# A change to a kernel

A Trainium2 kernel in raw Bass. Each change is traced through the code before it is run; then its result is given, and at the end why.

## The inputs

The reference program's inputs, by name, type and shape:

~~~text
x: float32 [3125, 128]
src: int32 [50000]
dst: int32 [50000]
edge_type_64: int32 [50000]
edge_weight1: float32 [50000, 1]
L0_gnn_W_in: float32 [128, 64]
L0_gnn_b_in: float32 [64]
L0_gnn_W_out: float32 [64, 128]
L0_gnn_b_out: float32 [128]
L1_gnn_weight: float32 [16, 128, 128]
L1_gnn_w_comp: float32 [64, 16]
L1_gnn_h_bias: float32 [128]
L1_gnn_loop_weight: float32 [128, 128]
~~~

## The kernel

This version passes the check below. Parts that the changes do not touch are left out, as marked.

~~~python
import itertools
from contextlib import ExitStack
import numpy as np
import concourse.bass as bass
from concourse import mybir
F32 = mybir.dt.float32
BF16 = mybir.dt.bfloat16
I32 = mybir.dt.int32
I16 = mybir.dt.int16
U16 = mybir.dt.uint16
ALU = mybir.AluOpType
ACT = mybir.ActivationFunctionType
AX = mybir.AxisListType
ds = bass.ds
P = 128
N = 3125
E = 50000
FEAT = 128
HID = 64
BASES = 16
TYPES = 64
LAYERS = 3
EPS = 1e-5
NG = -(-N // P)
NPAD = NG * P
NT = -(-E // P)
TAIL = E - (NT - 1) * P
TC = -(-NT // P)
WIN = 16
WPG = P // WIN
STAGES = WPG // 2
NW = NG * WPG
HI = P // WIN
LO = NPAD // HI
S = NT + NW - 1
U = 10
TURNS = S // U
HALF = S // 2
# ... lines 39 to 44 stand in the diff
FREE_SHIFT, FREE_MASK = 12, 0xFF
LAST_SHIFT = 20
ROW = 4
FAR = 4095
FIELDS = 5
# ... lines 50 to 55 stand in the diff
HU = U // 2
BANK_BITS = 3
GRING = 64
GSTEP = 4
BATCH = 5
STARTS = (0, 5, 10, 15, 19, 23, NG)
NB = len(STARTS) - 1
SIZES = tuple(hi - lo for lo, hi in zip(STARTS, STARTS[1:]))
assert all(n % 2 == 0 or n == BATCH for n in SIZES)
PC0 = 12
CT_TURNS = -(-NT // CCH)
H_TURNS = -(-NG // 4)
PART = 3 * HID
BASE = 10
MASK = (1 << BASE) - 1
BLOCK = 256
# ... lines 72 to 78 stand in the diff
assert N * DIV < 1 << 24 and all(n * DIV >> DIV_SHIFT == n // LO for n in range(N))
class Turn:
    def __init__(self, engine, name, top):
        self.engine, self.name, self.top = engine, name, top
# ... lines 83 to 104 left out
        return self.total, self.engine.snap(self.total, donate=True, min_val=1, max_val=self.top)
# ... lines 106 to 109 left out
def build(nc, x, src, dst, etype, norm, W_in, b_in, W_out, b_out, weight, w_comp, h_bias, loop_w, out):
    assert TURNS * U == S
    ctx = ExitStack()
    with ctx:
        def sb(name, shape, dt):
            return ctx.enter_context(nc.sbuf_tensor(name, shape, dt))
        def sem(name):
            return ctx.enter_context(nc.semaphore(name))
# ... lines 118 to 121 left out
        CT = sb("CT", [P, NG, NPAD], BF16)
        u0 = sb("u0", [P, NG, PART], BF16)
        ohbuf = sb("ohbuf", [P, U * (P + LO)], BF16)
        acc = sb("acc", [P, NG, HID], F32)
        stage = sb("stage", [P, WPG, LO], BF16)
        keys = sb("keys", [P, 2 * S], F32)
        key2, loP = keys[:, 0:S].bitcast(I16), keys[:, S:2 * S]
        tab_count = sb("tab_count", [1, TURNS, ROW], I32)
        tab_end = sb("tab_end", [1, NW // 2], I32)
        dlP = sb("dlP", [P, S], F32)
        src_col = sb("src_col", [P, NT], I32)
        iota16 = sb("iota16", [P, LO], I16)
        ident = sb("ident", [P, P], F32)
        ones_bf = sb("ones_bf", [P, P], BF16)
        zeros = sb("zeros", [P, LO], F32)
        dis = sb("dis", [P, NG], F32)
        small = sb("small", [P, 5, NG], F32)
        typ = sb("typ", [P, 1], F32)
        norm_col = sb("norm_col", [P, NT + 1], F32)
# ... lines 141 to 144 left out
        tab_sum = sb("tab_sum", [1, TURNS, 2], I32)
        tab_pair = sb("tab_pair", [1, TURNS], I32)
        tab_back = sb("tab_back", [1, NW // 2], I32)
        tab_tile = sb("tab_tile", [1, NT], U16)
        weights = sb("weights", [1, 2, U], F32)
# ... lines 150 to 156 left out
        ps = ctx.enter_context(nc.psum_tensor("ps", [P, 8, 512], F32))
# ... lines 158 to 160 left out
        at = [0]
# ... lines 162 to 171 left out
        at = [0]
        def carve(n):
            at[0] += n
            assert at[0] <= late.shape[1]
            return late[:, at[0] - n:at[0]]
        dst_i = carve(TC * P).bitcast(I32).rearrange("p (c e) -> p c e", c=TC)
        src_i = carve(TC * P).bitcast(I32).rearrange("p (c e) -> p c e", c=TC)
        norm_f = carve(TC * P).rearrange("p (c e) -> p c e", c=TC)
        src_f = carve(TC * P).rearrange("p (c e) -> p c e", c=TC)
        type_i = carve(TC * P).bitcast(I32).rearrange("p (c e) -> p c e", c=TC)
        type_b = carve(TC * P // 2).bitcast(BF16).rearrange("p (c e) -> p c e", c=TC)
        dl_i = carve(TC * P).bitcast(I32).rearrange("p (c e) -> p c e", c=TC)
        w16_i = carve(TC * P).bitcast(I32).rearrange("p (c e) -> p c e", c=TC)
        hi_i = carve(TC * P).bitcast(I32).rearrange("p (c e) -> p c e", c=TC)
        lo_i = carve(TC * P).bitcast(I32).rearrange("p (c e) -> p c e", c=TC)
# ... lines 187 to 197 stand in the diff
        tidx_i = carve(TC).bitcast(I32)
        tidx = carve(TC)
        wf_i = carve(TC).bitcast(I32)
# ... lines 201 to 219 stand in the diff
        at2 = [0]
        def carve2(n):
# ... lines 222 to 242 left out
        ld_type = sem("ld_type")
        types_cut = sem("types_cut")
        types_st = sem("types_st")
        ld_x = sem("ld_x")
        ld_par = sem("ld_par")
        pool_c = sem("pool_c")
        dve_c = sem("dve_c")
        act_c = sem("act_c")
        norm_made = sem("norm_made")
        pe_setup = sem("pe_setup")
        tables_in = sem("tables_in")
# ... lines 254 to 260 stand in the diff
        staged = sem("staged")
        ct_in = [sem(f"ct_in{r}") for r in range(STAGES)]
# ... lines 263 to 265 left out
        coef_cp = sem("coef_cp")
# ... lines 267 to 309 left out
        def _(sp):
# ... lines 311 to 321 left out
            sp.dma_start(x_sb[:, 0:NG - 1, :], x[0:(NG - 1) * P].rearrange("(g p) f -> p g f", p=P)).then_inc(ld_x, 16)
            sp.dma_start(x_sb[0:N - (NG - 1) * P, NG - 1, :], x[(NG - 1) * P:N]).then_inc(ld_x, 16)
            load_rows(norm_f, norm, ld_norm)
            load_rows(type_i, etype, ld_type)
            sp.dma_start(win_sb[:], W_in).then_inc(ld_par, 16)
            sp.dma_start(bin_sb[:], b_in.unsqueeze(0).broadcast_to([P, HID])).then_inc(ld_par, 16)
            for h in range(2):
                sp.dma_start(wc_sb[h:P:2, h, :], w_comp).then_inc(ld_par, 16)
# ... lines 330 to 341 stand in the diff
                sp.dma_start(wout2[h * HID:(h + 1) * HID, h, :], W_out).then_inc(ld_out, 16)
            sp.dma_start(bout, b_out.unsqueeze(0).broadcast_to([P, FEAT])).then_inc(ld_out, 16)
# ... lines 344 to 395 left out
        def _(pool):
# ... lines 397 to 413 left out
            def load_types(c, b):
                lo = c * (CCH * P)
                span = slice(lo, lo + CCH * P) if isinstance(c, int) else ds(lo, CCH * P)
                pool.dma_start(cbuf[:, b, :], types_dram[span].rearrange("(h e) -> h e", h=2).unsqueeze(0)
                               .broadcast_to([TYPES, 2, CHALF])).then_inc(et_in[b], 16)
            def reload_types(c, b):
                pool.wait_ge(coef_mm, c - (HALVES - 1))
                load_types(c, b)
            def store_coefs(c, b):
                pool.wait_ge(coef_cp, c + 1)
                at = c * (CCH * BASES)
                span = slice(at, at + CCH * BASES) if isinstance(c, int) else ds(at, CCH * BASES)
                pool.dma_start(coef_dram[:, span], coef_out[:, b]).then_inc(coef_st[b], 16)
            pool.wait_ge(types_st, 16)
# ... lines 428 to 436 stand in the diff
            for c in range(CT_TURNS - HALVES, CT_TURNS + 1):
                store_coefs(c - 1, (c - 1) % HALVES)
# ... lines 439 to 441 left out
            for b in range(NB):
                pool.wait_ge(x_in[b % 2], 16 * (b // 2 + 1) + (16 if b == NB - 1 else 0))
                rows = x2b[:, b % 2, 0:SIZES[b]]
                pool.tensor_tensor(rows, rows, bout.unsqueeze(1).broadcast_to([P, SIZES[b], FEAT]),
# ... lines 446 to 451 stand in the diff
                pool.indirect_dma_start(out=gring[:, (j + 1) % GRING, :], out_offset=None, in_=h2_dram,
                                        in_offset=bass.IndirectOffsetOnAxis(ap=src_col[:, tile:tile + 1], axis=0)
# ... lines 454 to 456 left out
            for first in range(GRING, NT, GSTEP):
                last = min(first + GSTEP, NT) - 1
                freed = NT - 1 - (last - GRING)
                pool.load(place, tab_tile[0:1, freed:freed + 1])
                pool.wait_ge(pair_in, pool.snap(place, min_val=1, max_val=2 * S))
# ... lines 462 to 465 left out
        def _(dve):
            count = [0]
            def step(ins, wait=True):
                count[0] += 1
                ins.then_inc(dve_c, 1)
                if wait:
                    dve.wait_ge(dve_c, count[0])
# ... lines 473 to 488 left out
            dve.sem_inc(tables_in, 1)
# ... lines 490 to 496 left out
            step(dve.tensor_copy(fields[:, 0], w16_i[:]), False)
            step(dve.tensor_copy(fields[:, 1], dl_i[:]), False)
# ... lines 499 to 507 stand in the diff
            step(dve.memset(end_f[:, 0:1], -1.0), False)
            step(dve.tensor_tensor(end_f[:, 1:], ps[:, 2, 0:NW], iota_s[:, 0:NW], ALU.add), False)
            dve.wait_ge(dve_c, count[0])
            for c in range(TC):
# ... lines 512 to 593 stand in the diff
            def finish_coefs(c, b, stored):
                dve.wait_ge(coef_mm, c + 1)
# ... lines 596 to 598 left out
                dve.tensor_tensor(coef_out[:, b].rearrange("p (h i b) -> p i h b", h=2, b=BASES),
                                  ps[:, COEF_BANK, 0:CCH * BASES].rearrange("p (i h b) -> p i h b", h=2, b=BASES),
                                  norm_col[:, tiles].rearrange("p (h i) -> p i h", h=2).unsqueeze(3)
                                  .broadcast_to([P, CCH // 2, 2, BASES]), ALU.mult).then_inc(coef_cp, 1)
            def onehots(c, phase, loaded=None, stored=None, coefs=True):
                for u in range(U):
                    h = (2 * phase + u // HU) % HALVES
                    s = c * U + u
                    col = slice(s, s + 1) if isinstance(s, int) else ds(s, 1)
                    if u % HU == 0:
                        if not isinstance(s, int) or s >= HALVES * HU:
                            dve.wait_ge(pairs_done, c * U + (u - (HALVES - 1) * HU))
                        cols = slice(s, s + HU) if isinstance(s, int) else ds(s, HU)
                        dve.tensor_tensor(ohA[h][:].rearrange("p u (k e) -> p u k e", e=2),
                                          iota16[:, 0:P].rearrange("p (k e) -> p k e", e=2).unsqueeze(1)
                                          .broadcast_to([P, HU, P // 2, 2]),
                                          key2.rearrange("p (s e) -> p s e", e=2)[:, cols, :].unsqueeze(2)
                                          .broadcast_to([P, HU, P // 2, 2]), ALU.is_equal).then_inc(oh_ready, 1)
                    dve.tensor_scalar(ohB[h][:, u % HU, :], iota16[:], loP[:, col], None, ALU.is_equal).then_inc(oh_ready, 1)
                    if u == COEF_TYPES and loaded is not None:
                        type_rows(c, phase, loaded)
# ... lines 620 to 633 stand in the diff
                            q * 16 + 16 * ((first + j - 1) // HALVES))
            for c in range(CT_TURNS - 2, CT_TURNS + 1):
                onehots(c, c % HALVES, 16 * (c // HALVES + 1) if c < CT_TURNS else None, 16 * ((c - 1) // HALVES))
# ... lines 637 to 680 left out
            for layer in range(LAYERS):
                for b in range(NB):
# ... lines 683 to 693 left out
                    rows = acc[:, STARTS[b]:STARTS[b + 1], :]
# ... lines 695 to 698 left out
                    else:
                        dve.wait_ge(dve_c, count[0])
                        dve.sem_inc(acc_done, 1)
                        if b:
                            between_blocks(b - 1)
# ... lines 704 to 709 stand in the diff
                dve.load(pairs.new_word(), tab_pair[0:1, row])
                counts = [pairs.first()]
# ... lines 712 to 746 left out
        def _(pe):
            pe.wait_ge(pool_c, PC0)
            pe.wait_ge(tables_in, 1)
            for h in range(2):
                for c in range(TC):
                    pe.matmul(ps[:, h, 0:HALF], ones_bf[:], stepM[:, c, h * HALF:(h + 1) * HALF],
                              start=(c == 0), stop=(c == TC - 1))
# ... lines 754 to 802 stand in the diff
            def bank_of(word, place):
                bits = fresh("bank")
# ... lines 805 to 812 left out
            def count_pairs(c, phase, coefs=True):
                pe.load(count_words, tab_count[0:1, slice(c, c + 1) if isinstance(c, int) else ds(c, 1), 0:2]
                        .rearrange("p c i -> p (c i)"))
                for u in range(U):
                    h = (2 * phase + u // HU) % HALVES
                    word = count_words[u // HU]
                    if u % HU == 0:
                        pe.wait_ge(oh_ready, c * (U + 2) + (u // HU + 1) * (HU + 1))
                        free = fresh("free")
                        pe.reg_alu(high_bits, word, FREE_SHIFT, ALU.logical_shift_right)
                        pe.reg_alu(free, high_bits, FREE_MASK, ALU.bitwise_and)
                        pe.wait_ge(slots_free, pe.snap(free, donate=True, min_val=1, max_val=FREE_MASK))
# ... lines 825 to 831 stand in the diff
                            n = 2 * BASES
                            for k in range(PARTS):
                                last = pe.matmul(ps[:, COEF_BANK, i * n:(i + 1) * n], cbuf[:, phase, i * P:(i + 1) * P],
# ... lines 835 to 844 stand in the diff
                for r in range(STAGES):
                    pe.wait_ge(ct_in[r], 32 * (k + 1))
                for m in range(NG):
                    last = pe.matmul(ps[:, 7, m:m + 1], CT[:, k, m * P:(m + 1) * P], ones_bf[:, 0:1],
# ... lines 849 to 856 left out
            for k in range((TURNS - CT_TURNS) * 2, NG):
                last = add_degrees(k)
# ... lines 859 to 925 left out
            for b in range(H_TURNS):
                if b >= 2:
                    pe.wait_ge(h2_copied, b - 1)
                for i in range(min(4, NG - 4 * b)):
                    last = pe.transpose(ps[:, RING + b % 2, i * P:(i + 1) * P], h2[:, 4 * b + i, :], ident[:])
                last.then_inc(h2_turned, 1)
            pe.wait_ge(h2_copied, H_TURNS)
            pe.wait_ge(ld_two, 48)
            def group_output(g):
                half = g % 2
                pe.wait_ge(zcopied, g * WPG + WPG)
                pe.wait_ge(routed, g + 1)
                bank = ps[:, ds(half + RING, 1), 0:P].rearrange("p a n -> p (a n)")
                for b in range(BASES):
# ... lines 940 to 945 stand in the diff
            def sum_pairs(c, between=None):
                n = TURNS - 1 - c if isinstance(c, int) else c * -1 + (TURNS - 1)
# ... lines 948 to 972 left out
            def turn_back(i):
# ... lines 974 to 977 left out
                for g in range(lo, hi):
                    last = pe.transpose(ps[:, 6 + i % 2, (g - lo) * P:(g - lo + 1) * P],
# ... lines 980 to 991 left out
            with pe.Fori(pe.snap(done_reg, min_val=0, max_val=NG - 1), NG) as g:
                group_output(g)
# ... lines 994 to 1016 stand in the diff
                return (word >> BASE) & MASK if j % 2 else word & MASK
            last_ends = [act.alloc_register(f"last_end{i}") for i in range(STAGES)]
            pair_end = act.alloc_register("pair_end")
            def copy_windows(g, phase, first=False):
                act.load(last_ends, tab_end[0:1, slice(0, STAGES) if first else ds(g * STAGES, STAGES)])
                for i in range(STAGES):
                    act.reg_alu(pair_end, last_ends[i], MASK, ALU.bitwise_and)
                    act.wait_ge(pairs_done, act.snap(pair_end, min_val=1, max_val=S))
                    if not first:
                        act.wait_ge(ct_in[i], g * 32)
                    bank = (phase * WPG + 2 * i) % CRING
# ... lines 1028 to 1048 left out
            def make_h2(b):
# ... lines 1050 to 1055 left out
                for i in range(SIZES[b]):
                    g = STARTS[b] + i
                    act.activation(h2b[:, b % 2, i, :], x2b[:, b % 2, i, :], ACT.Relu, bias=small[:, 1, g:g + 1],
                                   scale=small[:, 0, g:g + 1]).then_inc(h2_made, 1)
# ... lines 1060 to 1062 left out
                    make_h2(b - 1)
            make_h2(NB - 1)
            for b in range(H_TURNS):
# ... lines 1066 to 1071 stand in the diff
                first = (NG - 1 - k) * n if isinstance(k, int) else k * -n + (NG - 1) * n
                act.load(wreg, tab_back[0:1, slice(first, first + n) if isinstance(k, int) else ds(first, n)])
                for i in range(WPG):
                    j = WPG - 1 - i
                    bank = -j % RING
                    act.wait_ge(pairs2, window_end(j))
                    act.copy(zsb[:, half, :, j * WIN:(j + 1) * WIN],
                             ps[:, bank, 0:WIN * BASES].rearrange("p (b d) -> p b d", b=BASES)).then_inc(zcopied, 1)
                    act.wait_ge(zcopied, k * WPG + (i + 1))
                    act.copy(ps[:, bank, 0:WIN * BASES], zeros[:, 0:WIN * BASES]).then_inc(slots2, 1)
            def route(k, half):
                act.wait_ge(zgrp, k + 1)
                at = slice((NG - 1 - k) * P, (NG - k) * P) if isinstance(k, int) else ds(k * -P + (NG - 1) * P, P)
# ... lines 1085 to 1096 left out
def norm_stats(dve, step, rows, stats, mv, n):
    for g in range(n):
        step(dve.bn_stats(stats[:, g, :], rows[:, g, :]), g == n - 1)
    for g in range(n):
        step(dve.bn_aggr(mv[:, g, :], stats[:, g, :]), g == n - 1)
    step(dve.tensor_scalar(mv[:, 0:n, 1], mv[:, 0:n, 1], EPS, None, ALU.add))
def norm_scales(dve, step, mv, small, lo, hi):
    step(dve.reciprocal(small[:, 0, lo:hi], small[:, 0, lo:hi]))
    step(dve.scalar_tensor_tensor(small[:, 1, lo:hi], mv[:, lo:hi, 0], -1.0, small[:, 0, lo:hi], ALU.mult, ALU.mult))
# ... lines 1106 to 1121 left out
~~~

## The check

Each version is built for the chip and then run in the instruction-level simulator with its race detector on. The run must end, and the outputs must be finite and agree with the reference within bounds. A version can fail by a data race, a semaphore race, a deadlock, NaN or inf, wrong values, a read of memory that it has not written, or a refusal by the build. The simulator fills memory that was never written with NaN and refuses most reads of bytes that still belong to an earlier tile. The race detector takes semaphore waits and drains, with what follows from them, as order. Queue order serves between TensorE's matmuls and transposes, except in the row-tile case below; on another engine it does not order a compute instruction's write after an earlier compute instruction's read, whatever the distance. It also counts as data races, when nothing orders them, two engines on one PSUM bank and 32-partition quadrant, reads included; two matmuls from different row tiles of one tiling mode into one bank and quadrant; and two Pool instructions in which different Q7 cores both read or both write the same 16 partitions, the cores being counted from each operand's start partition. A wait on an engine's compute instruction covers its earlier compute instructions. Most reads of SBUF or PSUM bytes last written under another tensor's name are refused, padding included.

## Change 1, to the kernel above

~~~diff
--- before.py
+++ after.py
@@ -39,6 +39,9 @@
 RING = 4
 IOTA_BANK = 7
 IDLE_MM = 12
+H_FROM = 2
+STATS_EARLY = 10
+TAIL_TABLES, TAIL_H = 19, 22
 CRING = 6
 COEF_BANK = 6
 SIXTH, SIXTH_SHIFT = 10923, 16
@@ -50,6 +53,7 @@
 CCH = 8
 COEF_MM = 6
 COEF_TYPES, COEF_OUT = 4, 9
+H_AT = 256
 CHALF = CCH * P // 2
 PARTS = 3
 HALVES = 3
@@ -72,7 +76,6 @@
 assert max(S, NW, NT) <= MASK and NW % RING == 0 and RING == 4
 assert all(w * SIXTH >> SIXTH_SHIFT == w // CRING for w in range(NW)) and CRING <= 1 << BANK_BITS
 assert NW + CRING <= FREE_MASK
-AT = 320
 OUT_PARTS = tuple((max(g - 4, 3), g) for g in range(NG, 3, -4)) + ((0, 3),)
 SLOT = 256
 DIV, DIV_SHIFT = 5243, 21
@@ -187,11 +190,8 @@
         odd_i = carve(TC * P).bitcast(I32).rearrange("p (c e) -> p c e", c=TC)
         fields = carve(FIELDS * TC * P // 2).bitcast(BF16).rearrange("p (k c e) -> p k c e", k=FIELDS, c=TC)
         iota_i = carve(S).bitcast(I32)
-        iota_s = carve(S // 2).bitcast(I16)
         stepM = carve(TC * S // 2).bitcast(BF16).rearrange("p (c s) -> p c s", c=TC)
         onT = carve(TC * S // 2).bitcast(BF16).rearrange("p (c s) -> p c s", c=TC)
-        ts_s = carve(S // 2).bitcast(I16)
-        ws_s = carve(S // 2).bitcast(I16)
         bank_s = carve(S // 2).bitcast(I16)
         sixth_i = carve(S).bitcast(I32)
         words = carve(TURNS * 2)
@@ -201,19 +201,28 @@
         wf = carve(TC)
         af = carve(TC)
         endM = carve(TC * NW // 2).bitcast(BF16).rearrange("p (c w) -> p c w", c=TC)
-        end_f = carve(1 + NW)
-        rt_s = carve(S // 2).bitcast(I16)
-        grpM = carve(NG * (TURNS + 1)).rearrange("p (g n) -> p g n", g=NG)
-        grp_f = carve(TURNS + 1)
-        moves = carve(S)
-        bits = carve(TURNS)
-        moved = carve(2 * S).rearrange("p (k s) -> p k s", k=2)
-        turn_f = carve(TURNS + 1)
-        x_sb = carve(NG * FEAT).rearrange("p (g f) -> p g f", g=NG)
-        hT = carve(2 * 4 * P).rearrange("p (b n) -> p b n", b=2)
         stats = carve(NG * 6).rearrange("p (g k) -> p g k", g=NG)
         mv = carve(NG * 2).rearrange("p (g k) -> p g k", g=NG)
         typ_i = carve(1).bitcast(I32)
+        banked = carve(S)
+        at[0] = TAIL_TABLES * NPAD // 2
+        ts_s = carve(S // 2).bitcast(I16)
+        ws_s = carve(S // 2).bitcast(I16)
+        iota_s = carve(S // 2).bitcast(I16)
+        end_f = carve(1 + NW)
+        tile_f = carve(NT)
+        ws_f = carve(S)
+        moves = carve(S)
+        ts_last = carve(TURNS)
+        bits = carve(TURNS)
+        turn_f = carve(TURNS + 1)
+        ends_f = carve(NW // 2)
+        group_f = carve(TURNS)
+        grpM = carve(NG * (TURNS + 1)).rearrange("p (g n) -> p g n", g=NG)
+        grp_f = carve(TURNS + 1)
+        at[0] = TAIL_H * NPAD // 2
+        x_sb = carve(NG * FEAT).rearrange("p (g f) -> p g f", g=NG)
+        hT = carve(4 * P)
         win_sb = carve(HID)
         bin_sb = carve(HID)
         after = CT[:, :, :].rearrange("p g n -> p (g n)").bitcast(F32)
@@ -254,7 +263,16 @@
         htrans = sem("htrans")
         hcopied = sem("hcopied")
         hmul = sem("hmul")
-        setup_over = sem("setup_over")
+        hadded = sem("hadded")
+        src_made = sem("src_made")
+        slots_listed = sem("slots_listed")
+        turned = sem("turned")
+        cols_made = sem("cols_made")
+        sums_read = sem("sums_read")
+        counts_made = sem("counts_made")
+        pool_t = sem("pool_t")
+        parts_made = sem("parts_made")
+        rel_tables = sem("rel_tables")
         slots_free = sem("slots_free")
         oh_ready = sem("oh_ready")
         pairs_done = sem("pairs_done")
@@ -330,12 +348,18 @@
             sp.wait_ge(types_cut, 1)
             sp.dma_start(tiles_view(types_dram, 0, TC), type_b).then_inc(types_st, 16)
             sp.addr_align(BLOCK, offset=0, max_nops=0)
-            with sp.Fori(0, NG) as g:
-                for j in range(WPG):
-                    if j % 2 == 0:
-                        sp.wait_ge(staged, g * STAGES + (j // 2 + 1))
-                    sp.dma_start(CT[WIN * j:WIN * (j + 1), ds(g, 1), :].rearrange("d a (h l) -> d (a h) l", h=HI),
-                                 stage[:, j, :]).then_inc(ct_in[j // 2], 16)
+            def rows_out(first, last):
+                with sp.Fori(first, last) as g:
+                    for j in range(WPG):
+                        if j % 2 == 0:
+                            sp.wait_ge(staged, g * STAGES + (j // 2 + 1))
+                        sp.dma_start(CT[WIN * j:WIN * (j + 1), ds(g, 1), :].rearrange("d a (h l) -> d (a h) l", h=HI),
+                                     stage[:, j, :]).then_inc(ct_in[j // 2], 16)
+            rows_out(0, TAIL_TABLES)
+            sp.wait_ge(rel_tables, 1)
+            rows_out(TAIL_TABLES, TAIL_H)
+            sp.wait_ge(hadded, H_TURNS)
+            rows_out(TAIL_H, NG)
             sp.wait_ge(prop_done, (LAYERS - 1) * NG)
             sp.wait_ge(out_zero, 1)
             for h in range(2):
@@ -428,9 +452,82 @@
             for c in range(HALVES):
                 load_types(c, c)
             reload_types(HALVES, 0)
+            tabled = [0]
+            def step_t(ins, wait=True):
+                tabled[0] += 1
+                ins.then_inc(pool_t, 1)
+                if wait:
+                    pool.wait_ge(pool_t, tabled[0])
+            turn = lambda row: row[0:1, :].rearrange("p (c u) -> p c u", u=U)
+            last_of = lambda row: turn(row)[:, :, U - 1]
+            before = lambda hi: end_f[0:1, 0:NW].rearrange("p (w k) -> p w k", k=2)[:, :, hi]
+            def moves_of_turns():
+                pool.wait_ge(slots_listed, 1)
+                step_t(pool.memset(moves[0:1, 0:1], 0.0), False)
+                step_t(pool.tensor_copy(ts_last[0:1, :], last_of(ts_s)), False)
+                step_t(pool.tensor_copy(ws_f[0:1, :], ws_s[0:1, :]))
+                step_t(pool.tensor_tensor(moves[0:1, 1:S], ws_f[0:1, 1:S], ws_f[0:1, 0:S - 1], ALU.subtract))
+                step_t(pool.tensor_tensor(turn(moves), turn(moves), weights[:, 1].unsqueeze(1).broadcast_to([1, TURNS, U]),
+                                          ALU.mult))
+            def bits_of_turns():
+                step_t(pool.tensor_copy(bits[0:1, :], last_of(moves)))
+                for u in range(U - 1):
+                    step_t(pool.tensor_tensor(bits[0:1, :], bits[0:1, :], turn(moves)[:, :, u], ALU.add))
+            def words_of_turns():
+                step_t(pool.tensor_tensor(turn_f[0:1, 0:TURNS], bits[0:1, :], last_of(ws_f), ALU.subtract))
+                step_t(pool.tensor_scalar(tab_sum[:, :, 0], turn_f[0:1, 0:TURNS], float(NW), None, ALU.add), False)
+                step_t(pool.tensor_tensor(bits[0:1, :], bits[0:1, :], ts_last[0:1, :], ALU.add))
+                step_t(pool.tensor_scalar(tab_pair[:], bits[0:1, :], -1.0, float(NT + ((1 << U - 1) - 1 << BASE)),
+                                          ALU.mult, ALU.add))
+            def ends_of_windows():
+                step_t(pool.tensor_scalar(ends_f[0:1, :], before(1), float(1 << BASE), None, ALU.mult))
+                step_t(pool.tensor_tensor(ends_f[0:1, :], ends_f[0:1, :], before(0), ALU.add))
+                step_t(pool.tensor_scalar(tab_back[:], ends_f[0:1, :], -1.0, float((S - 1) * (MASK + 2)), ALU.mult, ALU.add))
+                step_t(pool.tensor_scalar(turn_f[0:1, :], iota_s[0:1, 0:TURNS + 1], float(U), -1.0, ALU.mult, ALU.add))
+            def groups_begun():
+                starts = end_f[0:1, 0:NW].rearrange("p (g w) -> p g w", w=WPG)[:, :, 0]
+                step_t(pool.tensor_tensor(grpM[0:1], starts.unsqueeze(2).broadcast_to([1, NG, TURNS + 1]),
+                                          turn_f[0:1, :].unsqueeze(1).broadcast_to([1, NG, TURNS + 1]), ALU.subtract))
+                step_t(pool.tensor_scalar(grpM[0:1], grpM[0:1], 0.0, None, ALU.is_ge))
+            def groups_added():
+                n = NG // 2
+                while n:
+                    step_t(pool.tensor_tensor(grpM[0:1, 0:n], grpM[0:1, 0:n], grpM[0:1, n:2 * n], ALU.add))
+                    if n % 2:
+                        step_t(pool.tensor_tensor(grpM[0:1, NG - 1], grpM[0:1, NG - 1], grpM[0:1, n - 1], ALU.add))
+                    n //= 2
+            def words_of_groups():
+                step_t(pool.tensor_copy(grp_f[0:1, :], grpM[0:1, NG - 1]))
+                step_t(pool.tensor_scalar(group_f[0:1, :], grp_f[0:1, 0:TURNS], 32.0, None, ALU.mult))
+                step_t(pool.tensor_tensor(group_f[0:1, :], group_f[0:1, :], grp_f[0:1, 1:TURNS + 1], ALU.add))
+                step_t(pool.tensor_copy(tab_sum[:, :, 1], group_f[0:1, :]))
+            def places_of_tiles():
+                pool.wait_ge(cols_made, 1)
+                step_t(pool.tensor_scalar(tab_tile[:], tile_f[0:1, :], -2.0, 2.0 * S, ALU.mult, ALU.add))
+                pool.sem_inc(rel_tables, 1)
             assert (CT_TURNS - 1 - HALVES) % HALVES == 0
+            peeled = 4 * HALVES
+            for c in range(peeled):
+                reload_types(c + 1 + HALVES, (c + 1) % HALVES)
+                store_coefs(c, c % HALVES)
+                if c == 2:
+                    moves_of_turns()
+                if c == 3:
+                    bits_of_turns()
+                if c == 4:
+                    words_of_turns()
+                if c == 5:
+                    ends_of_windows()
+                if c == 6:
+                    groups_begun()
+                if c == 7:
+                    groups_added()
+                if c == 8:
+                    words_of_groups()
+                if c == 9:
+                    places_of_tiles()
             pool.addr_align(BLOCK, offset=0, max_nops=0)
-            with pool.Fori(0, (CT_TURNS - 1 - HALVES) // HALVES) as q:
+            with pool.Fori(peeled // HALVES, (CT_TURNS - 1 - HALVES) // HALVES) as q:
                 for j in range(HALVES):
                     reload_types(q * HALVES + (j + 1 + HALVES), (j + 1) % HALVES)
                     store_coefs(q * HALVES + j, j)
@@ -446,6 +543,7 @@
                                    ALU.add).then_inc(biased, 1)
             for b in range(2):
                 pool.wait_ge(h2_st[b], 16 * ((NB + 1 - b) // 2))
+            pool.wait_ge(cols_made, 2)
             place = pool.alloc_register("tile_place")
             def gather(j):
                 tile = NT - 1 - j
@@ -499,9 +597,8 @@
             step(dve.tensor_copy(fields[:, 2], hi_i[:]), False)
             step(dve.tensor_tensor(fields[:, 3], lo_i[:], odd_i[:], ALU.subtract), False)
             step(dve.tensor_copy(fields[:, 4], odd_i[:]), False)
-            step(dve.tensor_copy(src_f[:], src_i[:]), False)
-            dve.wait_ge(ld_type, 16 * 3)
-            dve.tensor_copy(type_b[:], type_i[:]).then_inc(types_cut, 1)
+            step(dve.tensor_copy(src_f[:], src_i[:]))
+            dve.sem_inc(src_made, 1)
             dve.wait_ge(pe_setup, 1)
             for h in range(2):
                 step(dve.tensor_scalar(ts_s[:, h * HALF:(h + 1) * HALF], ps[:, h, 0:HALF], -1.0, None, ALU.add), False)
@@ -512,82 +609,60 @@
                 step(dve.tensor_scalar(onT[:, c, :], ts_s[:], tidx[:, c:c + 1], None, ALU.is_equal), False)
             dve.wait_ge(dve_c, count[0])
             dve.sem_inc(tables_in, 1)
-            step(dve.tensor_tensor(ws_s[:], iota_s[:], ts_s[:], ALU.subtract), False)
-            dve.wait_ge(ld_x, 32)
-            norm_stats(dve, step, x_sb, stats, mv, NG)
-            dve.sem_inc(norm_made, 1)
-            dve.wait_ge(act_c, 1)
-            norm_scales(dve, step, mv, small, 0, NG)
-            dve.sem_inc(norm_made, 1)
-            dve.wait_ge(pe_setup, 2)
-            pairs_of = lambda b: ps[:, b:b + 2, 0:HALF]
-            split = lambda row: row.rearrange("p (h s) -> p h s", h=2)
-            step(dve.scalar_tensor_tensor(split(dlP[:]), split(ws_s[:]), float(-WIN), pairs_of(0), ALU.mult, ALU.add))
-            for h in range(2):
-                twice = lambda rows: rows.unsqueeze(2).broadcast_to([P, HALF, 2])
-                step(dve.scalar_tensor_tensor(key2[:, h * S:(h + 1) * S].rearrange("p (s e) -> p s e", e=2),
-                                              twice(dlP[:, h * HALF:(h + 1) * HALF]), float(HI),
-                                              twice(ps[:, 2 + h, 0:HALF]), ALU.mult, ALU.add), False)
-            step(dve.tensor_copy(split(loP), pairs_of(4)), False)
-            step(dve.tensor_copy(src_col[:], ps[:, 6, 0:NT]), False)
-            step(dve.tensor_copy(norm_col[:], ps[:, 7, 0:NT + 1]), False)
-            whole = (TC - 1) * P
-            step(dve.tensor_scalar(tab_tile[:, 0:whole].rearrange("p (c t) -> p c t", t=P), ps[0:1, 0:TC - 1, AT:AT + P],
-                                   -2.0, 2.0 * S, ALU.mult, ALU.add), False)
-            step(dve.tensor_scalar(tab_tile[:, whole:NT], ps[0:1, TC - 1, AT:AT + NT - whole], -2.0, 2.0 * S,
-                                   ALU.mult, ALU.add), False)
-            dve.wait_ge(dve_c, count[0])
-            dve.sem_inc(tables_in, 1)
+            step(dve.tensor_tensor(ws_s[:], iota_s[:], ts_s[:], ALU.subtract))
+            dve.sem_inc(slots_listed, 1)
+            dve.wait_ge(ld_type, 16 * 3)
+            dve.tensor_copy(type_b[:], type_i[:]).then_inc(types_cut, 1)
             turn = lambda row: row[0:1, :].rearrange("p (c u) -> p c u", u=U)
-            turn_at = lambda row, u: turn(row)[:, :, u]
-            pair_of = lambda lo: end_f[0:1, 1:].rearrange("p (w k) -> p w k", k=2)[:, :, lo]
+            halves_of = lambda row: row[0:1, :].rearrange("p (n k) -> p n k", k=HU)
             dve.wait_ge(pool_c, PC0 + 2 * U)
-            step(dve.memset(moves[0:1, 0:1], 0.0), False)
-            step(dve.tensor_tensor(moves[0:1, 1:S], ws_s[0:1, 1:S], ws_s[0:1, 0:S - 1], ALU.subtract))
             step(dve.tensor_scalar(sixth_i[0:1, :], ws_s[0:1, :], float(SIXTH), None, ALU.mult))
             step(dve.tensor_single_scalar(sixth_i[0:1, :], sixth_i[0:1, :], SIXTH_SHIFT, ALU.arith_shift_right))
             step(dve.scalar_tensor_tensor(bank_s[0:1, :], sixth_i[0:1, :], float(-CRING), ws_s[0:1, :], ALU.mult, ALU.add))
-            for k, row in enumerate((bank_s, moves)):
-                step(dve.tensor_tensor(turn(moved[:, k]), turn(row), weights[:, k].unsqueeze(1).broadcast_to([1, TURNS, U]),
-                                       ALU.mult), k == 1)
-            halves_of = lambda row: row[0:1, :].rearrange("p (n k) -> p n k", k=HU)
-            step(dve.tensor_reduce(words[0:1, :], halves_of(moved[:, 0]), AX.X, ALU.add))
+            step(dve.tensor_tensor(turn(banked), turn(bank_s), weights[:, 0].unsqueeze(1).broadcast_to([1, TURNS, U]),
+                                   ALU.mult))
+            step(dve.tensor_reduce(words[0:1, :], halves_of(banked), AX.X, ALU.add))
             step(dve.scalar_tensor_tensor(words[0:1, :], halves_of(ws_s)[:, :, HU - 1], float(1 << FREE_SHIFT), words[0:1, :],
                                           ALU.mult, ALU.add))
             step(dve.tensor_single_scalar(tab_count[:, :, 0:2], words[0:1, :].rearrange("p (c i) -> p c i", i=2),
                                           float(CRING << FREE_SHIFT), ALU.add), False)
-            step(dve.tensor_reduce(bits[0:1, :], turn(moved[:, 1]), AX.X, ALU.add))
-            step(dve.scalar_tensor_tensor(tab_sum[:, :, 0], turn_at(ws_s, U - 1), -1.0, bits[0:1, :], ALU.mult, ALU.add), False)
-            step(dve.scalar_tensor_tensor(tab_pair[:], turn_at(ts_s, U - 1), 1.0, bits[0:1, :], ALU.mult, ALU.add))
-            step(dve.tensor_single_scalar(tab_sum[:, :, 0], tab_sum[:, :, 0], float(NW), ALU.add), False)
-            step(dve.tensor_scalar(tab_pair[:], tab_pair[:], -1.0, float(NT + ((1 << U - 1) - 1 << BASE)), ALU.mult, ALU.add), False)
-            step(dve.tensor_single_scalar(tab_end[:], pair_of(1), 1.0, ALU.add), False)
-            before = lambda hi: end_f[0:1, 0:NW].rearrange("p (w k) -> p w k", k=2)[:, :, hi]
-            step(dve.scalar_tensor_tensor(tab_back[:], before(1), float(1 << BASE), before(0), ALU.mult, ALU.add))
-            step(dve.tensor_scalar(tab_back[:], tab_back[:], -1.0, float((S - 1) * (MASK + 2)), ALU.mult, ALU.add), False)
-            step(dve.tensor_scalar(turn_f[0:1, :], iota_s[0:1, 0:TURNS + 1], float(U), -1.0, ALU.mult, ALU.add))
-            starts = end_f[0:1, 0:NW].rearrange("p (g w) -> p g w", w=WPG)[:, :, 0]
-            step(dve.tensor_tensor(grpM[0:1], starts.unsqueeze(2).broadcast_to([1, NG, TURNS + 1]),
-                                   turn_f[0:1, :].unsqueeze(1).broadcast_to([1, NG, TURNS + 1]), ALU.is_ge))
-            step(dve.tensor_reduce(grp_f[0:1, :], grpM[0:1].rearrange("p g c -> p c g"), AX.X, ALU.add))
-            step(dve.scalar_tensor_tensor(tab_sum[:, :, 1], grp_f[0:1, 0:TURNS], 32.0, grp_f[0:1, 1:TURNS + 1],
-                                          ALU.mult, ALU.add), False)
-            dve.wait_ge(dve_c, count[0])
-            dve.sem_inc(tables_in, 1)
-            def finish_h():
+            step(dve.tensor_single_scalar(tab_end[:], end_f[0:1, 1:].rearrange("p (w k) -> p w k", k=2)[:, :, 1], 1.0, ALU.add))
+            dve.sem_inc(counts_made, 1)
+            pairs_of = lambda b: ps[:, b:b + 2, 0:HALF]
+            split = lambda row: row.rearrange("p (h s) -> p h s", h=2)
+            twice = lambda rows: rows.unsqueeze(2).broadcast_to([P, HALF, 2])
+            def stats_of(groups):
+                for g in groups:
+                    step(dve.bn_stats(stats[:, g, :], x_sb[:, g, :]), False)
+            dve.wait_ge(pe_setup, 2)
+            step(dve.scalar_tensor_tensor(split(dlP[:]), split(ws_s[:]), float(-WIN), pairs_of(0), ALU.mult, ALU.add))
+            dve.wait_ge(pe_setup, 3)
+            for h in range(2):
+                step(dve.scalar_tensor_tensor(key2[:, h * S:(h + 1) * S].rearrange("p (s e) -> p s e", e=2),
+                                              twice(dlP[:, h * HALF:(h + 1) * HALF]), float(HI),
+                                              twice(ps[:, 2 + h, 0:HALF]), ALU.mult, ALU.add), h == 1)
+            dve.sem_inc(sums_read, 1)
+            dve.wait_ge(ld_x, 32)
+            stats_of(range(0, STATS_EARLY))
+            dve.wait_ge(pe_setup, 4)
+            step(dve.tensor_copy(split(loP), pairs_of(4)))
+            dve.sem_inc(sums_read, 1)
+            def finish_stats():
+                stats_of(range(STATS_EARLY, NG))
+                dve.wait_ge(dve_c, count[0])
+                for g in range(NG):
+                    step(dve.bn_aggr(mv[:, g, :], stats[:, g, :]), g == NG - 1)
+                step(dve.tensor_scalar(mv[:, 0:NG, 1], mv[:, 0:NG, 1], EPS, None, ALU.add))
+                dve.sem_inc(norm_made, 1)
                 dve.wait_ge(ld_par, 64)
                 step(dve.tensor_copy(wc_parts[:, 0], wc_sb[:]))
                 step(dve.tensor_tensor(wc_rest[:], wc_sb[:], wc_parts[:, 0], ALU.subtract))
                 step(dve.tensor_copy(wc_parts[:, 1], wc_rest[:]))
                 step(dve.tensor_tensor(wc_parts[:, 2], wc_rest[:], wc_parts[:, 1], ALU.subtract))
-                dve.wait_ge(hmul, H_TURNS)
-                for bank in range(4, 8):
-                    lo = 8 * (bank - 4)
-                    n = min(8, NG - lo)
-                    step(dve.tensor_tensor(acc[:, lo:lo + n, :], ps[:, bank, 0:n * HID].rearrange("p (g h) -> p g h", h=HID),
-                                           bin_sb[:, :].unsqueeze(1).broadcast_to([P, n, HID]), ALU.add), False)
-                dve.wait_ge(dve_c, count[0])
-                dve.sem_inc(setup_over, 1)
+                dve.sem_inc(parts_made, 1)
+                dve.wait_ge(act_c, 1)
+                norm_scales(dve, step, mv, small, 0, NG)
+                dve.sem_inc(norm_made, 1)
             def type_rows(c, b, loaded):
                 dve.wait_ge(et_in[b], loaded)
                 dve.tensor_scalar(cbuf[:, b, :], cbuf[:, b, :], typ[:, 0:1], None, ALU.is_equal).then_inc(typed, 1)
@@ -620,14 +695,38 @@
                     if u == COEF_OUT and coefs:
                         finish_coefs(c - 1, (phase - 1) % HALVES, stored)
             onehots(0, 0, 16, coefs=False)
-            finish_h()
+            finish_stats()
+            dve.wait_ge(cols_made, 3)
             for c in range(1, HALVES + 1):
                 onehots(c, c % HALVES, 16 * (c // HALVES + 1), 16 if c > HALVES else None)
             onehots(HALVES + 1, 1, 32, 16)
+            def copy_turned(q):
+                n = min(4, NG - 4 * q)
+                dve.wait_ge(htrans, q + 1)
+                if q:
+                    dve.wait_ge(hmul, q)
+                dve.tensor_copy(hT[:, 0:n * P], ps[:, 7, 0:n * P]).then_inc(hcopied, 1)
+            def add_bias(q):
+                n = min(4, NG - 4 * q)
+                dve.wait_ge(hmul, q + 1)
+                dve.tensor_tensor(acc[:, 4 * q:4 * q + n, :],
+                                  ps[:, COEF_BANK, H_AT:H_AT + n * HID].rearrange("p (g h) -> p g h", h=HID),
+                                  bin_sb[:, :].unsqueeze(1).broadcast_to([P, n, HID]), ALU.add).then_inc(hadded, 1)
+            first = HALVES + 2
+            peeled = -(-(H_FROM + 2 * H_TURNS + 3 - first) // HALVES)
+            assert H_FROM + 2 >= HALVES + 1
+            copy_turned(0)
+            for c in range(first, first + peeled * HALVES):
+                onehots(c, c % HALVES, 16 * (c // HALVES + 1), 16 * ((c - 1) // HALVES))
+                if (c - H_FROM) % 2 == 0:
+                    q = (c - H_FROM) // 2 - 1
+                    if 1 <= q < H_TURNS:
+                        copy_turned(q)
+                    if 1 <= q <= H_TURNS:
+                        add_bias(q - 1)
             dve.addr_align(BLOCK, offset=0, max_nops=0)
-            first = HALVES + 2
             assert (CT_TURNS - first) % HALVES == 2
-            with dve.Fori(0, (CT_TURNS - first) // HALVES) as q:
+            with dve.Fori(peeled, (CT_TURNS - first) // HALVES) as q:
                 for j in range(HALVES):
                     phase = (first + j) % HALVES
                     onehots(q * HALVES + (first + j), phase, q * 16 + 16 * ((first + j) // HALVES + 1),
@@ -704,6 +803,7 @@
             between_blocks(NB - 1)
             step(dve.tensor_copy(ps[:, IOTA_BANK, 0:WIN], iota16[:, 0:WIN]))
             dve.wait_ge(ld_coef, 16)
+            dve.wait_ge(rel_tables, 1)
             pairs = Turn(dve, "pair", NT)
             def operands(c, first=False, nodes=ps[:, IOTA_BANK, 0:WIN], between=None):
                 row = slice(TURNS - 1 - c, TURNS - c) if isinstance(c, int) else ds(c * -1 + (TURNS - 1), 1)
@@ -754,49 +854,57 @@
             for c in range(TC):
                 last = pe.matmul(ps[:, 2, 0:NW], ones_bf[:], endM[:, c, :], start=(c == 0), stop=(c == TC - 1))
             last.then_inc(pe_setup, 1)
-            pe.wait_ge(tables_in, 2)
-            for bank, parts in ((0, (0, 1)), (2, (2,)), (4, (3, 4))):
+            for c in range(TC):
+                n = min(P, NT - c * P)
+                last = pe.matmul(ps[0:1, 5, c * P:c * P + n], af[:, c:c + 1], ident[:, 0:n], start=True, stop=True)
+            last.then_inc(turned, 1)
+            pe.wait_ge(src_made, 1)
+            for c in range(TC):
+                n = min(P, NT - c * P)
+                last = pe.matmul(ps[:, 6, c * P:c * P + n], src_f[:, c, :], ident[:, 0:n], start=True, stop=True)
+            last.then_inc(turned, 1)
+            def pick(bank, parts):
                 for h in range(2):
                     for k in parts:
                         for c in range(TC):
-                            pe.matmul(ps[:, bank + h, 0:HALF], fields[:, k, c, :], onT[:, c, h * HALF:(h + 1) * HALF],
-                                      start=(k == parts[0] and c == 0), stop=(k == parts[-1] and c == TC - 1))
-            for c in range(TC):
-                n = min(P, NT - c * P)
-                pe.matmul(ps[:, 6, c * P:c * P + n], src_f[:, c, :], ident[:, 0:n], start=True, stop=True)
+                            last = pe.matmul(ps[:, bank + h, 0:HALF], fields[:, k, c, :], onT[:, c, h * HALF:(h + 1) * HALF],
+                                             start=(k == parts[0] and c == 0), stop=(k == parts[-1] and c == TC - 1))
+                last.then_inc(pe_setup, 1)
+            pe.wait_ge(tables_in, 2)
+            pick(0, (0, 1))
+            pick(2, (2,))
+            pe.wait_ge(cols_made, 1)
+            pick(4, (3, 4))
             pe.wait_ge(ld_norm, 16 * 3)
             for c in range(TC):
                 n = min(P, NT + 1 - c * P)
-                pe.matmul(ps[:, 7, c * P:c * P + n], norm_f[:, c, :], ident[:, 0:n], start=True, stop=True)
-            for c in range(TC):
-                last = pe.matmul(ps[0:1, c, AT:AT + P], af[:, c:c + 1], ident[:], start=True, stop=True)
-            last.then_inc(pe_setup, 1)
-            pe.wait_ge(tables_in, 3)
-            pe.wait_ge(ld_par, 64)
+                last = pe.matmul(ps[:, 7, c * P:c * P + n], norm_f[:, c, :], ident[:, 0:n], start=True, stop=True)
+            last.then_inc(turned, 1)
+            zb, zw = zeros[:, 0:P // 2].bitcast(BF16), zeros[:, 0:256].bitcast(BF16)
+            for r in range(CRING):
+                if r % 4 == 0:
+                    pe.wait_ge(sums_read, r // 4 + 1)
+                pe.matmul(ps[:, r, :], zb, zw, start=True, stop=True).then_inc(slots_free, 1 if r < CRING - 1 else CRING)
+            pe.wait_ge(counts_made, 1)
             def turn_x(q):
                 n = min(4, NG - 4 * q)
                 pe.wait_ge(act_c, 1 + 4 * q + n)
-                if q >= 2:
-                    pe.wait_ge(hcopied, q - 1)
+                if q == 0:
+                    pe.wait_ge(cols_made, 3)
                 for i in range(n):
-                    last = pe.transpose(ps[:, q % 2, i * P:(i + 1) * P], x_sb[:, 4 * q + i, :], ident[:])
+                    last = pe.transpose(ps[:, 7, i * P:(i + 1) * P], x_sb[:, 4 * q + i, :], ident[:])
                 last.then_inc(htrans, 1)
-            turn_x(0)
-            for q in range(H_TURNS):
-                if q + 1 < H_TURNS:
-                    turn_x(q + 1)
+            def times_w_in(q):
+                n = min(4, NG - 4 * q)
                 pe.wait_ge(hcopied, q + 1)
-                n = min(4, NG - 4 * q)
+                if q == 0:
+                    pe.wait_ge(ld_par, 64)
+                else:
+                    pe.wait_ge(hadded, q)
                 for i in range(n):
-                    at = (q % 2 * 4 + i) * HID
-                    last = pe.matmul(ps[:, 4 + q // 2, at:at + HID], hT[:, q % 2, i * P:(i + 1) * P],
+                    last = pe.matmul(ps[:, COEF_BANK, H_AT + i * HID:H_AT + (i + 1) * HID], hT[:, i * P:(i + 1) * P],
                                      win_sb[:], start=True, stop=True)
                 last.then_inc(hmul, 1)
-            pe.wait_ge(tables_in, 4)
-            pe.wait_ge(setup_over, 1)
-            zb, zw = zeros[:, 0:P // 2].bitcast(BF16), zeros[:, 0:256].bitcast(BF16)
-            for r in range(CRING):
-                pe.matmul(ps[:, r, :], zb, zw, start=True, stop=True).then_inc(slots_free, 1 if r < CRING - 1 else CRING)
             numbers = itertools.count()
             def fresh(name):
                 return pe.alloc_register(f"{name}{next(numbers)}")
@@ -825,7 +933,10 @@
                     pe.matmul(bank_of(word, u % HU), ohA[h][:, u % HU, :], ohB[h][:, u % HU, :], start=False,
                               stop=True, skip_group_check=True).then_inc(pairs_done, 1)
                     if coefs and u == COEF_MM:
-                        if not (isinstance(c, int) and c == 0):
+                        if isinstance(c, int) and c == 0:
+                            pe.wait_ge(parts_made, 1)
+                            pe.wait_ge(cols_made, 2)
+                        else:
                             pe.wait_ge(coef_cp, c)
                         pe.wait_ge(typed, c + 1)
                         for i in range(CCH // 2):
@@ -835,10 +946,18 @@
                                                  wc_parts[:, k].rearrange("p h b -> p (h b)"), start=(k == 0),
                                                  stop=(k == PARTS - 1))
                         last.then_inc(coef_mm, 1)
-            count_pairs(0, 0)
+            assert (CT_TURNS - 1) % HALVES == 0
+            peeled = -(-(H_FROM + 2 * H_TURNS) // HALVES)
+            for c in range(1 + peeled * HALVES):
+                count_pairs(c, c % HALVES)
+                if c >= H_FROM and (c - H_FROM) % 2 == 0:
+                    q = (c - H_FROM) // 2
+                    if 1 <= q <= H_TURNS:
+                        times_w_in(q - 1)
+                    if q < H_TURNS:
+                        turn_x(q)
             pe.addr_align(BLOCK, offset=0, max_nops=0)
-            assert (CT_TURNS - 1) % HALVES == 0
-            with pe.Fori(0, (CT_TURNS - 1) // HALVES) as q:
+            with pe.Fori(peeled, (CT_TURNS - 1) // HALVES) as q:
                 for j in range(1, HALVES + 1):
                     count_pairs(q * HALVES + j, j % HALVES)
             def add_degrees(k):
@@ -940,6 +1059,7 @@
                     rows = zsb[:, ds(half, 1), b, :].rearrange("p a d -> p (a d)")
                     pe.matmul(bank, wrel[:, b, :], rows, start=(b == 0), stop=False)
                 pe.matmul(bank, loopw[:], h2T[:, ds(g * -P + (NG - 1) * P, P)], start=False, stop=True).then_inc(zgrp, 1)
+            pe.wait_ge(rel_tables, 1)
             summed = Turn(pe, "sum", NW)
             groups_reg = pe.alloc_register("groups")
             done_reg, now_reg = (pe.alloc_register(n) for n in ("groups_done", "groups_now"))
@@ -994,23 +1114,19 @@
             turn_back(len(OUT_PARTS) - 1)
         @block.scalar
         def _(act):
+            act.wait_ge(turned, 1)
+            act.copy(tile_f[0:1, :], ps[0:1, 5, 0:NT]).then_inc(cols_made, 1)
+            act.wait_ge(turned, 2)
+            act.copy(src_col[:], ps[:, 6, 0:NT]).then_inc(cols_made, 1)
+            act.wait_ge(turned, 3)
+            act.copy(norm_col[:], ps[:, 7, 0:NT + 1]).then_inc(cols_made, 1)
             act.wait_ge(norm_made, 1)
             act.activation(small[:, 0, :], mv[:, :, 1], ACT.Sqrt).then_inc(act_c, 1)
             act.wait_ge(norm_made, 2)
-            def copy_turned(q):
-                n = min(4, NG - 4 * q)
-                act.wait_ge(htrans, q + 1)
-                if q >= 2:
-                    act.wait_ge(hmul, q - 1)
-                act.copy(hT[:, q % 2, 0:n * P], ps[:, q % 2, 0:n * P]).then_inc(hcopied, 1)
             for g in range(NG):
                 act.activation(x_sb[:, g, :], x_sb[:, g, :], ACT.Relu, bias=small[:, 1, g:g + 1],
                                scale=small[:, 0, g:g + 1]).then_inc(act_c, 1)
-                if g % 4 == 3 and g > 4:
-                    copy_turned(g // 4 - 1)
-            for q in range(NG // 4 - 1, H_TURNS):
-                copy_turned(q)
-            act.wait_ge(tables_in, 4)
+            act.wait_ge(counts_made, 1)
             wreg = [act.alloc_register(f"end{i}") for i in range(WPG // 2)]
             def window_end(j):
                 word = act.snap(wreg[j // 2], min_val=1, max_val=S * (MASK + 2))
@@ -1066,6 +1182,7 @@
                 act.wait_ge(h2_turned, b + 1)
                 n = min(4, NG - 4 * b) * P
                 act.copy(h2T[:, b * 4 * P:b * 4 * P + n], ps[:, RING + b % 2, 0:n]).then_inc(h2_copied, 1)
+            act.wait_ge(rel_tables, 1)
             act.sem_inc(routed, 2)
             def copy_sums(k, half):
                 n = WPG // 2
~~~

### Trace

1. Hunks, in order.
- Constants `H_FROM=2`, `STATS_EARLY=10`, `TAIL_TABLES=19`, `TAIL_H=22`, `H_AT=256`; `AT` removed.
- Carve: tables move to CT row 19, `x_sb`, `hT` (one buffer), `win_sb`, `bin_sb` to row 22.
- New semaphores; `setup_over` gone.
- SP: CT row stores split at 19 (`rel_tables`) and 22 (`hadded`).
- Pool: turn tables built between coefficient turns; `cols_made >= 2` before gathers.
- DVE: setup reordered; `copy_turned` (bank 7 to `hT`), `add_bias` (bank 6, columns 256..511) interleaved with `onehots`.
- PE: banks 5, 6, 7 transposed early; `pick` signals thrice; zeroing waits on `sums_read`; `turn_x`/`times_w_in` inside counting.
- ACT: three PSUM copies to `tile_f`, `src_col`, `norm_col`; new `rel_tables` waits.

2. Numbers: NG=25, NPAD=3200, NT=391, TC=4, NW=200, S=590, TURNS=59, HALF=295, CT_TURNS=49, H_TURNS=7. A CT row is 1600 fp32 words.

3. Space. Tables from word 30400: 295·3+201+391+590+590+59+59+60+100+59+1500+60 = 4554, ending at 34954, under 35200 (row 22). Tail: 3200+512+64+64 = 3840, ending 39040, under 40000. The front carve: nine 512 blocks and one 256, then 512+1280+590+1180+1180+295+590+118 plus small items, about 12500, under 30400. The definition of `late` is left out; the offsets imply it starts at CT.

4. Loop bounds. DVE: first=5, peeled=ceil(14/3)=5, c=5..19; `Fori(5, 14)` resumes at c=20; (49−5)%3=2 holds. PE: peeled=ceil(16/3)=6, c=0..18; `Fori(6,16)` resumes at c=19. Pool: c=0..11, `Fori(4,15)` resumes at 12. No gap or repeat.

5. Pool operand legality. All table operands are SBUF, partition 0, so core 0 alone reads and writes; no two-core clash. Each `tensor_tensor` has fp32 on all sides (`ws_f`, `ts_last` exist for that). Comparison goes through `tensor_scalar`. Whether the builder limits Pool's casting outputs, the Trainium skill does not say.

6. Pool values. `bits` = last + u=0..8: the full sum. `groups_added`: n=12 adds 12..23 into 0..11; n=6; n=3 adds 3..5 into 0..2, then row 2 into row 24; n=1 adds row 1 into 0, then row 0 into 24. All 25 rows end in row 24. `starts − turn_f >= 0` equals the old `is_ge`. `tab_back` peaks near 589·1025, exact in fp32. `bits` is overwritten after its reader, the waited step that writes `turn_f`; `turn_f` is rewritten after waited steps. Ordered.

7. Setup banks. Is bank 5 overwritten by `pick(4)` before ACT reads it? `pe.wait_ge(cols_made, 1)` closes it. `pick(0)` and `pick(2)` overwrite banks 0..2 after `tables_in >= 2`, which follows the waited reads for `ts_s` and `end_f`. Zeroing r=0..3 waits `sums_read 1` (after `dlP` and `key2`, h==1 waited); r=4,5 waits `sums_read 2` (`loP`, waited). Bank 6: first coef matmul waits `cols_made 2`. Bank 7: `turn_x(0)` waits `cols_made 3`. ACT reads banks 5, 6, 7 while DVE reads 0..2 or later 4, 5; DVE's bank 5 read follows `pe_setup 4`, hence `cols_made 1`.

8. Bank 7 ring. `turn_x(q)` lost its `hcopied` wait. At c=2+2q, `times_w_in(q-1)` runs first and waits `hcopied >= q`, so `copy_turned(q-1)` is finished. `hT` rewrite waits `hmul >= q`. `add_degrees` writes bank 7 after `times_w_in(6)` waited `hcopied 7`. Closed.

9. Bank 6 is now shared: coefs in columns 0..127, H in 256..511. Disjoint columns still collide per bank and quadrant (the Trainium skill, "PSUM — Partial Sum Buffer"), so each PE write needs order against each DVE read.
PE order: coef(c) at u=6 of turn c; `times_w_in(q-1)` after turn 2q+2. DVE order: `finish_coefs(c-1)` at u=9 of `onehots(c)`; `add_bias(q-1)` after `onehots(2q+4)`.

10. Does `times_w_in` race `finish_coefs`? Take q=2. PE: coef(6), W(1), coef(7). DVE after `onehots(6)`: `copy_turned(1)`, `add_bias(0)`; fc(6) lies in `onehots(7)`. W(1) waits `hcopied 2`, which is `copy_turned(2-1)`, issued after `onehots(6)`, and `hadded 1`. So W(1) is ordered after fc(5), but not after fc(6). fc(6) waits `coef_mm >= 7`, coef(6) only. Other DVE waits before fc(6): `pairs_done >= c*U + u − 10`, at c=7, u=5 value 65, pair 64, in turn 6, before W(1). The `hmul` waits so far reach 1. The store wait in `finish_coefs` is left out; its argument `stored` counts Pool stores of earlier coefs: store(c) waits `coef_cp c+1`, preceded by `reload_types` waiting `coef_mm >= c+2`. For fc(6), slot 0, the store is store(3), behind `coef_mm 5` and DVE/ACT setup semaphores. None of it reaches W(1).

11. The reload route. `type_rows(7)` at u=4 of `onehots(7)` waits for load 7, issued after `coef_mm >= 5`. Again earlier than W(1). So the PE write `ps[:, COEF_BANK, H_AT + i*HID: ...]` of W(1) and the DVE read `ps[:, COEF_BANK, 0:CCH*BASES]` of fc(6) have no order either way, on all four quadrants of bank 6.

12. The first instance, q=1. W(0) follows turn 4 and waits `hcopied 1`, from `copy_turned(0)` after `onehots(4)`, which contains fc(3). fc(4) is in `onehots(5)` u=9 and waits `coef_mm 5`; highest `pairs_done` wait is 45, inside turn 4. W(0) follows all of those on PE and precedes coef(5). Neither waits for the other: unordered at once, and in time W(0) issues three pair matmuls after coef(4), just as fc(4) is released.

13. `add_bias(0)` after `onehots(6)` waits `hmul 1`. coef(5) is covered through fc(5). coef(6) waits `coef_cp 6` (fc(5)) and `typed 7`, both earlier than `add_bias(0)` on DVE. So coef(6) writing bank 6 and `add_bias(0)` reading it are unordered too. Data survives `start=True`, since only bits clear, so values alone would hold.

14. Deadlock. `copy_turned(0)` needs `htrans 1`: PE finishes turn 2 (needs `onehots(2)`, fc(1)) and `act_c >= 5`, released by `norm_made 2` in `finish_stats`. DVE `cols_made 3` precedes ACT's Sqrt wait. `finish_stats` waits `act_c 1` after raising `norm_made 1`. `rel_tables` comes at Pool c=9, needing coef turns near 11, far before SP row 19. `hadded 7` comes at DVE c=18. No cycle.

15. Front carve against CT row stores. `stats`, `mv` sit near row 7; `mv` is read in `norm_scales` before `onehots(1)`, and later rows are staged behind later pairs. Row 0 stores overlap `dst_i`, `src_i`, `norm_f`; `norm_f` is read by PE before the zeroing matmuls. `type_b` in row 1 is read by the `types_st` DMA, which Pool waits on before the first types load that `typed` and coef(0) follow. No earlier fault is shown.

16. Semaphores: new ones each have one incrementing engine; `cols_made` thresholds follow ACT's own three copies. No ambiguous wait found.

17. Weighing. The bank 6 conflict between `times_w_in(0)` and `finish_coefs(4)` has no ordering on any schedule and recurs at each q, joined by `add_bias` against coef matmuls. A build refusal of a Pool operand would come earlier but is not shown by the printed lines. The forecast is a PSUM bank data race near turn 4 to 5.

Verdict before the run: it fails with a data race (chance of passing: 7 in 100).

### Result

The version failed with a data race.

~~~text
PsumBankConflict: PSUM bank conflict (core 0): PE WRITE(ps) and the earlier DVE READ(ps) both use PSUM bank 6, partitions 0-31, and nothing orders them: the earlier instruction is DVE instruction #193 and engine PE is only synchronized with DVE instructions through #179.
Prior Instruction I-2637 : DVE TensorTensor wait:S[coef_st1]>=16 out=[dt.float32@coef_out_set+128:[[384, 128], [16, 4], [64, 2], [1, 16]]] in=[dt.float32@ps_set+3072:[[4096, 128], [1, 128]], dt.float32@norm_col_set+32:[[392, 128], [1, 4], [4, 2], [0, 16]]] op=AluOpType.mult  update:S[coef_cp]++1
Current Instruction I-5539 :  PE Matmult wait:S[ld_par]>=64 out=[dt.float32@ps_set+3328:[[4096, 128], [1, 64]]] in=[dt.float32@CT_set+38912:[[40000, 128], [1, 64]], dt.float32@CT_set+38400:[[40000, 128], [1, 128]]] start_tensor_calc=True stop_tensor_calc=True tile_size=(128, 128) tile_position=(0, 0) 
~~~

## Trying a fix

Step 12 holds: the PE write at bank 6, column 256, is `times_w_in(0)`, and DVE #193 is `finish_coefs(4)`, waiting on `coef_st1` at 16. Step 13's `add_bias` against a later coefficient matmul is the same slip. Both need PE waits, on `coef_cp` and `hadded`.

~~~diff
--- before.py
+++ after.py
@@ -939,4 +939,6 @@
                         else:
                             pe.wait_ge(coef_cp, c)
+                        if isinstance(c, int) and (c - H_FROM) % 2 == 0 and 1 <= (c - H_FROM) // 2 - 1 <= H_TURNS:
+                            pe.wait_ge(hadded, (c - H_FROM) // 2 - 1)
                         pe.wait_ge(typed, c + 1)
                         for i in range(CCH // 2):
@@ -954,4 +956,5 @@
                     q = (c - H_FROM) // 2
                     if 1 <= q <= H_TURNS:
+                        pe.wait_ge(coef_cp, c + 1)
                         times_w_in(q - 1)
                     if q < H_TURNS:
~~~

After turn c, PE waits for `finish_coefs(c)`; the next one waits for a matmul behind `times_w_in`. From turn 6 to 18, each even turn's coefficient matmuls follow `add_bias`. DVE reaches both points with pair waits no later than the turn before, so no cycle appears. The last wait, `hadded` at 7 in turn 18, is inside the unrolled part. A fault in the moved CT regions or left-out code may still have been hidden. Chance of passing: 80 in 100.

The patched version passed the check.

The run confirms that the two waits leave no conflict the detector sees; the patched version was not run on a chip. The patch cures both faults and keeps the shared bank. It gives up overlap: after even turns 4 to 16, PE waits for `finish_coefs(c)` before the next turn's pair matmuls, and in even turns 6 to 18 the coefficient matmuls wait for the `add_bias` that follows `onehots(c)`. "Both need PE waits" is too strong: `add_bias` inside `finish_coefs`, behind its `coef_mm` wait, would order the second pair. No run tested either hunk alone, and no message names the second pair; it is read from the printed code.

## Why change 1 failed

The rule is in the message and in the Trainium skill, "PSUM — Partial Sum Buffer": two engines on one bank and quadrant collide even at disjoint columns. A chip would raise `PSUM_COLLISION` when they overlap, and the read can return wrong data. Before the change the `W_in` products used banks 4 to 7 and ended before counting, behind `setup_over`; from then on `coef_mm` and `coef_cp` ordered bank 6.

The trace in hindsight. Step 12 decided it, and step 9 supplied the rule; step 13 found the second pair that the patched version also orders. Step 3 counts the blocks rightly (nine of 512 words, `type_b` at 256, then `odd_i` at 512), but its total of about 12500 is too high: the listed blocks give 10609, and the five `TC` items (20), `endM` (400), `stats` (150), `mv` (50), `typ_i` (1) and `banked` (590) bring it to 11820, still under 30400. Step 10 rested on the left-out store wait; the message shows one of its kind, `coef_st1 >= 16`. Step 3 inferred that `late` starts at CT; `hT` at `CT_set+38400` confirms it. Step 5's doubt on Pool operands is settled: the build accepted them. Step 7 leaves out bank 3 among the banks that DVE reads: `key2` takes `ps[:, 2 + h, 0:HALF]`. Step 15 leaves out `src_f`, whose first 64 words (1536 to 1599) also lie in row 0; PE reads them before the zeroing matmuls too.

To carry over. When a second result is placed in spare columns of a PSUM bank that another pipeline already uses, check every access of each user against every access of the other that runs on a different engine and touches the same quadrant, reads and writes alike, in both directions; disjoint columns give no protection within a bank and quadrant.
